# A change to a kernel

A Trainium2 kernel in raw Bass. Each change is traced through the code before it is run; then its result is given, and at the end why.

## The inputs

From the reference program:

~~~python
kernel_name = 'mk_seq_preln_d1_jaxref_r8_e08e81'
~~~

The reference program's inputs, by name, type and shape:

~~~text
L0_attn_x: float32 [4, 1024, 128]
L0_attn_w_in: float32 [128, 384]
L0_attn_w_gate: float32 [128, 256]
L0_attn_b_gate: float32 [256]
L0_attn_amplitudes: float32 [16, 21]
L0_attn_sharpness: float32 [16, 21]
L0_attn_offsets: float32 [16, 21]
L0_ffn_weight: float32 [128, 128]
L0_ffn_bias: float32 [128]
~~~

## The kernel

This version passes the check below. Parts that the changes do not touch are left out, as marked.

~~~python
from contextlib import ExitStack
import numpy as np
import concourse.bass as bass
from concourse import mybir
F32 = mybir.dt.float32
F16 = mybir.dt.float16
BF16 = mybir.dt.bfloat16
I32 = mybir.dt.int32
ALU = mybir.AluOpType
ACT = mybir.ActivationFunctionType
AX = mybir.AxisListType
B, S, D = 4, 1024, 128
H, KB = 16, 21
HD = D // H
P = 128
NTOK = B * S
NT = NTOK // P
TB = S // P
HALF = 512
PAIRS = H * KB
PG = 3
PP = PAIRS // PG
GN = 2 * S
# ... lines 24 to 26 left out
VW = 32
EPS = 1e-5
QSCALE = float(HD) ** -0.5
SAFE = 60.0
FP8_MAX = 448.0
DPG = 3
SETS = 4
LAG = 2
DPH = DPG * TB
def attention_block(nc, io, out):
    with ExitStack() as ctx:
        def sb(name, shape, dt):
            return ctx.enter_context(nc.sbuf_tensor(name, shape, dt))
        def sem(name):
            return ctx.enter_context(nc.semaphore(name))
        def dram(name, shape, dt):
            return nc.dram_tensor(name, shape, dt, kind="Internal").ap()
# ... lines 44 to 71 left out
        qb = [sb(f"qb{p}", [P, NTOK], F16) for p in range(2)]
        kb = [sb(f"kb{p}", [P, NTOK], F16) for p in range(2)]
# ... lines 74 to 85 left out
        split = sb("split", [P, 4, NTOK], F16)
        splitf = split[:, :, :].rearrange("p a c -> p (a c)").bitcast(F32)
        gauss = [t128[0][0:PP, :], t128[1][0:PP, :], o_sbs[0:PP, :, :].rearrange("p a c -> p (a c)")]
        ps = ctx.enter_context(nc.psum_tensor("ps", [P, 8, HALF], F32))
        def banks(a, n):
            return ps[:, a:a + n, :].rearrange("p a c -> p (a c)")
# ... lines 92 to 98 left out
        zeros = sb("zeros", [P, HALF], F16)
# ... lines 100 to 111 left out
        def chain(eng, ins):
            dve_count[0] += 1
            ins.then_inc(dve_done, 1)
            eng.wait_ge(dve_done, dve_count[0])
# ... lines 116 to 132 left out
        v_ready = sem("v_ready")
        qh_ready = sem("qh_ready")
        kh_ready = sem("kh_ready")
        v_copied = sem("v_copied")
        ql_ready = sem("ql_ready")
        kl_ready = sem("kl_ready")
        sq_ready = sem("sq_ready")
        sqk_ready = sem("sqk_ready")
# ... lines 141 to 143 left out
        gsum_ready = sem("gsum_ready")
        gh_ready = sem("gh_ready")
        gl_ready = sem("gl_ready")
        bnd_ready = sem("bnd_ready")
        bndT_ready = sem("bndT_ready")
        bndr_ready = sem("bndr_ready")
        bndt_ready = sem("bndt_ready")
        m_out = sem("m_out")
        bg_out = sem("bg_out")
        qk_out = sem("qk_out")
        g_out = sem("g_out")
        filled = sem("filled")
        hsel_ready = sem("hsel_ready")
        bg_ready = sem("bg_ready")
        head_in = [sem(f"head_in{p}") for p in range(2)]
        vst_in = sem("vst_in")
        groups_done = sem("groups_done")
        o_ready = [sem(f"o_ready{c}") for c in range(2)]
        o_stored = [sem(f"o_stored{p}") for p in range(2)]
        g_row = sem("g_row")
        g_stored = sem("g_stored")
        def tiles(b):
            return slice(b * TB, (b + 1) * TB)
        def cols(b):
            return slice(b * S, (b + 1) * S)
        def back(b):
            return slice(S - 1 + b * S, b * S - 1 if b else None, -1)
        def slice_of(t, h, rows, width):
            v = t[h, :]
            return bass.AP(tensor=v.tensor, offset=v.offset, ap=[[1, rows], [1, width]])
        def load_bias(eng, h, p, done):
            eng.dma_start(t128[p][:, 0:T128W], slice_of(g_dram, h, P, T128W)).then_inc(done, 16)
        def load_bias_parts(eng, h, p, done):
            eng.dma_start(t64[p][0:64, 0:T64W], slice_of(gh_dram, h, 64, T64W)).then_inc(done, 16)
            eng.dma_start(t64[p][64:P, 0:T64W], slice_of(gl_dram, h, 64, T64W)).then_inc(done, 16)
        def load_qk(eng, h, p, done):
            for rep in range(2):
                eng.dma_start(qb[p][16 * rep:16 * rep + 16, :],
                              q_dram.rearrange("a (h d) n -> h a d n", d=HD)[h]).then_inc(done, 16)
            for hl in range(2):
                for rep in range(2):
                    r = 16 * hl + 8 * rep
                    eng.dma_start(kb[p][r:r + 8, :],
                                  k_dram.rearrange("a (h d) n -> h a d n", d=HD)[h, hl]).then_inc(done, 16)
        def load_maxima(eng, h, p, done):
            eng.dma_start(qb[p][32:33, :], m_dram[h, :].rearrange("(a n) -> a n", a=1)).then_inc(done, 16)
        LOADS = 10
        LOADS_G = 7
        def copy_v(eng, h, p):
            eng.tensor_copy(vst[p][:, :, 0:HD], v_all[:, :, :].rearrange("p n (h d) -> p h n d", d=HD)[:, h])\
               .then_inc(vst_in, 1)
        x_t = io["x"].rearrange("b (n p) d -> p (b n) d", p=P)
        NEG1_PAIR = float(np.array([-1.0, -1.0], np.float16).view(np.float32)[0])
        fills = [[(zeros[:, :].bitcast(F32), 0.0), (minus_half[:, :], -0.5), (ones_row[:, :], 1.0), (bg_ones[:, :], 1.0)], []]
        for p in range(2):
            for t in (qb[p], kb[p]):
                fills[p].append((t[32:64, :].bitcast(F32), 0.0))
                fills[p].append((t[64:P, :].bitcast(F32), 0.0))
            fills[p].append((kb[p][32:33, :].bitcast(F32), NEG1_PAIR))
            fills[p].append((vst[p][:, :, :], 0.0))
            fills[p].append((vst[p][:, :, HD:HD + 1], 1.0))
        fills[1].append((rd[:, :], 1.0))
        FILLS0 = len(fills[0])
        FILLS = FILLS0 + len(fills[1])
        with nc.Block() as block:
            @block.sync
            def _(eng):
                def load_x(b):
                    eng.dma_start(x_sb[:, tiles(b), :], x_t[:, tiles(b), :]).then_inc(x_in[b], 16)
                load_x(0)
                with nc.allow_non_contiguous_dma(reason="336 parameters"):
                    for dst, name in ((off, "offsets"), (shp, "sharpness"), (amp, "amplitudes")):
                        eng.dma_start(dst[:, :], io[name].rearrange("h k -> (h k)")
                                      .rearrange("(g p) -> p g", p=PP)).then_inc(par_in, 16)
                load_x(1)
                eng.dma_start(rel, bass.AP(tensor=io["c_rel"].tensor, offset=0,
                                           ap=[[0, PP], [1, GN]])).then_inc(rel_in, 16)
                eng.dma_start(sel[:, :, :], io["c_sel"]).then_inc(sel_in, 16)
                eng.dma_start(hsel[:, :], io["c_hsel"]).then_inc(sel_in, 16)
                load_x(2)
                load_x(3)
                eng.dma_start(ident2[:, :], io["c_ident2"]).then_inc(consts_in, 16)
                eng.dma_start(bgate[:, :], io["b_gate"].rearrange("(a n) -> a n", a=1)).then_inc(consts_in, 16)
                eng.dma_start(wffn[:, :], io["w_ffn"]).then_inc(consts_in, 16)
                eng.dma_start(wgate[:, :], io["w_gate"]).then_inc(consts_in, 16)
                eng.dma_start(ffn_bias[:, :], bass.AP(tensor=io["ffn_bias"].tensor, offset=0,
                                                      ap=[[0, P], [1, D]])).then_inc(consts_in, 16)
                eng.wait_ge(filled, 1)
                eng.dma_start(m_dram.rearrange("h (a c) -> (h a) c", c=HALF), zeros[:, :]).then_inc(m_out, 16)
                def store_qk(b):
                    for ready, part, dst, hl in ((qh_ready, 0, q_dram, 0), (kh_ready, 2, k_dram, 0),
                                                 (ql_ready, 1, q_dram, 1), (kl_ready, 3, k_dram, 1)):
                        eng.wait_ge(ready, b + 1)
                        eng.dma_start(dst[hl, :, cols(b)], split[:, part, cols(b)]).then_inc(qk_out, 16)
                store_qk(0)
                store_qk(1)
                eng.wait_ge(gh_ready, 1)
                eng.wait_ge(gl_ready, 1)
                for src, dst in ((gv, g_dram), (gvh, gh_dram), (gvl, gl_dram)):
                    eng.dma_start(dst.rearrange("h (c n) -> c h n", n=HALF), src[:, :]).then_inc(g_out, 16)
                eng.wait_ge(filled, FILLS0)
                eng.wait_ge(m_out, 16)
                load_maxima(eng, 0, 0, head_in[0])
                eng.wait_ge(g_out, 16 * 3)
                load_bias(eng, 0, 0, head_in[0])
                load_bias_parts(eng, 0, 0, head_in[0])
                store_qk(B - 2)
                eng.wait_ge(bg_ready, 1)
                eng.dma_start(bg_dram.rearrange("(o a) c -> o a c", o=1), bg_parts[:, :, :]).then_inc(bg_out, 16)
                store_qk(B - 1)
                eng.wait_ge(bg_out, 16)
                eng.dma_start(bg_rows[:, :], bg_dram).then_inc(bg_out, 16)
                eng.wait_ge(qk_out, 16 * 4 * B)
                load_qk(eng, 0, 0, head_in[0])
                eng.wait_ge(bg_out, 32)
            @block.gpsimd
            def _(eng):
                count = [0]
                def fill(n):
                    for dst, value in fills[0][count[0]:count[0] + n]:
                        if count[0]:
                            eng.wait_ge(filled, count[0])
                        eng.memset(dst, value).then_inc(filled, 1)
                        count[0] += 1
                def inverse_std(b):
                    eng.wait_ge(filled, count[0])
                    eng.wait_ge(var_ready, b + 1)
                    eng.tensor_scalar(st[:, 1, tiles(b)], mv[:, tiles(b), 1], EPS, None, ALU.add)\
                       .then_inc(rstd_ready, 1)
                    eng.wait_ge(rstd_ready, 2 * b + 1)
                    eng.tensor_tensor(st[:, 0, tiles(b)], st[:, 1, tiles(b)], minus_half[:, tiles(b)], ALU.pow)\
                       .then_inc(rstd_ready, 1)
                def square(b, i, ready):
                    part = split[:, 2 * i, cols(b)]
                    eng.wait_ge(filled, count[0])
                    eng.wait_ge(ready, b + 1)
                    eng.tensor_tensor(sq[b][:, i, :], part, part, ALU.mult).then_inc(sq_ready, 1)
                fill(6)
                inverse_std(0)
                eng.wait_ge(rstd_ready, 2)
                fill(2)
                inverse_std(1)
                eng.wait_ge(rstd_ready, 4)
                fill(2)
                inverse_std(2)
                square(0, 0, qh_ready)
                eng.wait_ge(rstd_ready, 6)
                eng.wait_ge(sq_ready, 1)
                fill(1)
                square(0, 1, kh_ready)
                inverse_std(3)
                square(1, 0, qh_ready)
                eng.sem_inc(groups_done, SETS)
                eng.sem_inc(o_stored[0], 16 * B)
                eng.sem_inc(o_stored[1], 16 * B)
                eng.sem_inc(o_ready[0], 1)
                eng.sem_inc(o_ready[1], 1)
                eng.sem_inc(g_row, 1)
                eng.sem_inc(g_stored, 16)
                square(2, 0, qh_ready)
                square(3, 0, qh_ready)
                eng.wait_ge(v_copied, B)
                copy_v(eng, 0, 0)
            @block.scalar
            def _(eng):
                eng.dma_start(ident[:, :], io["c_ident"]).then_inc(ident_in, 16)
                eng.dma_start(win[:, :], io["w_in"]).then_inc(win_in, 16)
                def square(g):
                    if g == 0:
                        eng.wait_ge(rel_in, 16)
                        eng.wait_ge(par_ready, 1)
                    eng.activation(gauss[g], rel, ACT.Square, bias=noff[:, g:g + 1]).then_inc(square_ready, 1)
                def gaussian(g):
                    eng.wait_ge(square_ready, g + 1)
                    eng.activation(gauss[g], gauss[g], ACT.Exp, scale=nshp[:, g:g + 1]).then_inc(exp_ready, 1)
                def turn(b):
                    eng.wait_ge(xnT_ready, b + 1)
                    eng.activation(xT[:, cols(b)], banks(0, 2), ACT.Copy).then_inc(xT_ready, 1)
                def q_high(b):
                    eng.wait_ge(q_ready, b + 1)
                    eng.activation(split[:, 0, back(b)], banks(2, 2), ACT.Copy, scale=QSCALE).then_inc(qh_ready, 1)
                def k_high(b):
                    eng.wait_ge(k_ready, b + 1)
                    eng.activation(split[:, 2, cols(b)], banks(4, 2), ACT.Copy).then_inc(kh_ready, 1)
                def v_copy(b):
                    eng.wait_ge(v_ready, b + 1)
                    eng.activation(v_all[:, tiles(b), :].rearrange("p n d -> p (n d)"), banks(6, 2), ACT.Copy)\
                       .then_inc(v_copied, 1)
                def k_square(b):
                    eng.wait_ge(kh_ready, b + 1)
                    eng.activation(sq[b][:, 1, :], split[:, 2, cols(b)], ACT.Square).then_inc(sqk_ready, 1)
                for step, n in ((square, 0), (turn, 0), (square, 1), (square, 2), (q_high, 0), (gaussian, 0),
                                (turn, 1), (k_high, 0), (v_copy, 0), (gaussian, 1), (q_high, 1), (turn, 2),
                                (gaussian, 2), (k_high, 1), (q_high, 2), (turn, 3), (k_square, 1), (k_high, 2),
                                (v_copy, 1), (k_square, 2), (v_copy, 2), (q_high, 3), (k_high, 3),
                                (k_square, 3)):
                    step(n)
                v_copy(B - 1)
            @block.vector
            def _(eng):
                def stats_of(b):
                    eng.wait_ge(x_in[b], 16)
                    for n in range(b * TB, (b + 1) * TB):
                        last = eng.bn_stats(stats[:, n, :], x_sb[:, n, :])
                    last.then_inc(stats_ready, 1)
                def moments(b):
                    eng.wait_ge(stats_ready, b + 1)
                    for n in range(b * TB, (b + 1) * TB):
                        last = eng.bn_aggr(mv[:, n, :], stats[:, n, :])
                    last.then_inc(var_ready, 1)
                def normalise(b):
                    eng.wait_ge(rstd_ready, 2 * b + 2)
                    for n in range(b * TB, (b + 1) * TB):
                        last = eng.tensor_scalar(xn[:, n, :], x_sb[:, n, :], mv[:, n, 0:1],
                                                 st[:, 0, n:n + 1], ALU.subtract, ALU.mult)
                    last.then_inc(xn_ready, 1)
                def q_low(b):
                    eng.wait_ge(qh_ready, b + 1)
                    eng.scalar_tensor_tensor(out=split[:, 1, back(b)], in0=banks(2, 2), scalar=QSCALE,
                                             in1=split[:, 0, back(b)], op0=ALU.mult, op1=ALU.subtract)\
                       .then_inc(ql_ready, 1)
                def k_low(b):
                    eng.wait_ge(kh_ready, b + 1)
                    eng.tensor_tensor(split[:, 3, cols(b)], banks(4, 2), split[:, 2, cols(b)], ALU.subtract)\
                       .then_inc(kl_ready, 1)
                stats_of(0)
                moments(0)
# ... lines 371 to 425 left out
            def _(eng):
                def turn(b):
                    if b == 0:
                        eng.wait_ge(ident_in, 16)
                    eng.wait_ge(xn_ready, b + 1)
                    if b >= 1:
                        eng.wait_ge(xT_ready, b)
                    for n in range(TB):
                        last = eng.transpose(banks(0, 2)[:, n * P:(n + 1) * P], xn[:, b * TB + n, :], ident[:, :])
                    last.then_inc(xnT_ready, 1)
                def q_of(b):
                    eng.wait_ge(xT_ready, b + 1)
                    if b == 0:
                        eng.wait_ge(win_in, 16)
                    if b >= 1:
                        eng.wait_ge(ql_ready, b)
                    for c in range(2):
                        last = eng.matmul(ps[:, 2 + c, :], win[:, 2 * D:3 * D],
                                          xT[:, b * S + c * HALF:b * S + (c + 1) * HALF], start=True, stop=True)
                    last.then_inc(q_ready, 1)
                def k_of(b):
                    if b >= 1:
                        eng.wait_ge(kl_ready, b)
                    for c in range(2):
                        last = eng.matmul(ps[:, 4 + c, :], win[:, 0:D],
                                          xT[:, b * S + c * HALF:b * S + (c + 1) * HALF], start=True, stop=True)
                    last.then_inc(k_ready, 1)
                def v_of(b):
                    if b >= 1:
                        eng.wait_ge(v_copied, b)
                    for n in range(TB):
                        last = eng.matmul(banks(6, 2)[:, n * P:(n + 1) * P],
                                          xT[:, b * S + n * P:b * S + (n + 1) * P], win[:, D:2 * D],
                                          start=True, stop=True)
                    last.then_inc(v_ready, 1)
                def bias_vectors():
                    eng.wait_ge(sel_ready, 1)
                    eng.wait_ge(v_copied, 1)
                    for g in range(PG):
                        eng.wait_ge(exp_ready, g + 1)
                        for c in range(4):
                            last = eng.matmul(ps[32 * c:32 * c + 32, 6, :], sel[:, g, :],
                                              gauss[g][:, c * HALF:(c + 1) * HALF],
                                              start=(g == 0), stop=(g == PG - 1))
                    last.then_inc(gsum_ready, 1)
                def norms(i):
                    for c in range(2):
                        for b in range(B):
                            last = eng.matmul(ps[32 * b:32 * b + 32, 2 * i + c, :], hselb[:, :],
                                              sq[b][:, i, c * HALF:(c + 1) * HALF],
                                              start=True, stop=True)
                    last.then_inc(norm_ready, 1)
                eng.wait_ge(filled, 1)
                for _ in range(26):
                    eng.matmul(ps[:, 7, :], zeros[:, 0:P], zeros[:, :], start=True, stop=True)
                turn(0)
                q_of(0)
# ... lines 483 to 501 left out
                norms(0)
                eng.wait_ge(ql_ready, B)
                eng.wait_ge(sqk_ready, 3)
                norms(1)
                eng.wait_ge(bnd_ready, 1)
                eng.wait_ge(kl_ready, B)
                eng.transpose(ps[0:3, 4, 0:P], bnd[:, 0:3], ident[:, :]).then_inc(bndT_ready, 1)
                eng.wait_ge(bndr_ready, 1)
                eng.transpose(ps[0:1, 5, 0:3], bndr[0:3, :], ident[0:3, 0:3]).then_inc(bndt_ready, 1)
        m_sb = sb("m_sb", [P, NT], F32)
        m_row = sb("m_row", [NT, P], F16)
        g_loaded = sem("g_loaded")
        g_steps = sem("g_steps")
        g_scores = sem("g_scores")
        g_again = sem("g_again")
        g_summed = sem("g_summed")
        g_max = sem("g_max")
        g_turned = sem("g_turned")
        zsum = [pbuf[:, i, :] for i in range(2)]
        with nc.Block() as block:
            @block.sync
            def _(eng):
                f = eng.value_load(flag[0:1, 0:1], min_val=0, max_val=1)
                with eng.If(f == 1):
                    eng.wait_ge(head_in[0], 16 * LOADS)
                    with eng.Fori(0, H) as h:
                        eng.wait_ge(g_row, h + 1)
                        eng.sem_inc(g_steps, 1)
                        load_qk(eng, h, 0, g_loaded)
                        load_bias(eng, h, 0, g_loaded)
                        eng.wait_ge(g_row, h + 2)
                        eng.sem_inc(g_steps, 1)
                        eng.dma_start(m_dram[h, :].rearrange("(n p) -> n p", p=P), m_row[:, :])\
                           .then_inc(g_stored, 16)
                        eng.wait_ge(g_stored, h * 16 + 32)
                        eng.sem_inc(g_steps, 1)
                    load_qk(eng, 0, 0, g_again)
                    load_bias(eng, 0, 0, g_again)
                    load_maxima(eng, 0, 0, g_again)
                    eng.wait_ge(g_again, 16 * (LOADS_G + 1))
                    eng.sem_inc(g_steps, 1)
            @block.tensor
            def _(eng):
                f = eng.value_load(flag[0:1, 0:1], min_val=0, max_val=1)
                with eng.If(f == 1):
                    with eng.Fori(0, H) as h:
                        eng.wait_ge(g_loaded, h * (16 * LOADS_G) + 16 * LOADS_G)
                        for n in range(NT):
                            b = n // TB
                            if n >= 2:
                                eng.wait_ge(g_summed, h * NT + (n - 1))
                            for c in range(2):
                                last = eng.matmul(ps[:, 2 * (n % 2) + c, :], qb[0][0:32, n * P:(n + 1) * P],
                                                  kb[0][0:32, b * S + c * HALF:b * S + (c + 1) * HALF],
                                                  start=True, stop=True)
                            last.then_inc(g_scores, 1)
                        eng.wait_ge(g_max, h * NT + NT)
                        eng.transpose(ps[0:NT, 4, 0:P], m_sb[:, :], ident[:, :]).then_inc(g_turned, 1)
            @block.vector
            def _(eng):
                f = eng.value_load(flag[0:1, 0:1], min_val=0, max_val=1)
                with eng.If(f == 1):
                    with eng.Fori(0, H) as h:
                        for n in range(NT):
                            c0 = (n % TB) * P
                            eng.wait_ge(g_scores, h * NT + (n + 1))
                            eng.tensor_tensor(zsum[n % 2], banks(2 * (n % 2), 2), t128[0][:, c0:c0 + S],
                                              ALU.add).then_inc(g_summed, 1)
                            eng.wait_ge(g_summed, h * NT + (n + 1))
                            eng.tensor_reduce(m_sb[:, n:n + 1], zsum[n % 2], AX.X, ALU.max).then_inc(g_max, 1)
                        eng.wait_ge(g_turned, h + 1)
                        eng.wait_ge(g_stored, h * 16 + 16)
                        eng.tensor_copy(m_row[:, :], ps[0:NT, 4, 0:P]).then_inc(g_row, 1)
        queue_steps = sem("queue_steps")
        sd_ready = sem("sd_ready")
# ... lines 577 to 583 left out
        z_ready = sem("z_ready")
        p_ready = sem("p_ready")
        GPH = TB
        acc = banks(6, 2)
        def copy_half(eng, p, c):
            src, dst = ps[:, 6 + c, :], o_sb[p][:, S - 1 - c * HALF:(S - 1 - (c + 1) * HALF if c == 0 else None):-1]
            if c == 0:
                return eng.tensor_copy(dst, src)
            return eng.activation(dst, src, ACT.Copy)
        def settled(eng, s, value):
            eng.wait_ge(s, value)
            eng.sem_inc(queue_steps, 1)
        def slot(g, b):
            n = 4 * (g % SETS) + b
            return pbuf[:, n, :] if n < 8 else splitf[:, (n - 8) * S:(n - 7) * S]
        def unit(k):
            return 2 * (k % 2)
        def send_denominators(eng, p):
            eng.dma_start(dc[p][:, :], o_sb[p][HD:P:32, :]).then_inc(den_in[p], 16)
        def spread_inverses(eng, p):
            for b in range(B):
                r = r_dram[p, b]
                eng.dma_start(rd[32 * b:32 * b + HD, :],
                              bass.AP(tensor=r.tensor, offset=r.offset, ap=[[0, HD], [1, S]])).then_inc(rd_in, 16)
        with nc.Block() as block:
            @block.sync
            def _(eng):
                def load(h, p):
                    if not isinstance(h, int):
                        h = nc.s_assert_within(h, 0, H - 1, skip_runtime_bounds_check_because="the branches around it keep it in range")
                    load_qk(eng, h, p, head_in[p])
                    load_bias(eng, h, p, head_in[p])
                    load_bias_parts(eng, h, p, head_in[p])
                    load_maxima(eng, h, p, head_in[p])
                def normalise_and_store(h, p, before):
                    if not isinstance(h, int):
                        h = nc.s_assert_within(h, 0, H - 1, skip_runtime_bounds_check_because="the branches around it keep it in range")
                    send_denominators(eng, p)
                    settled(eng, inv_ready[p], before + 1)
                    eng.dma_start(r_dram[p].rearrange("b (j c) -> (b j) c", c=B * S // P), dc[p][:, :])\
                       .then_inc(inv_out[p], 16)
                    settled(eng, inv_out[p], before * 16 + 16)
                    spread_inverses(eng, p)
                    settled(eng, o_norm, h + 1)
                    for b in range(B):
                        eng.dma_start(o_dram[b].rearrange("h r n -> h r n")[h],
                                      o_sb[p][32 * b:32 * b + HD, :]).then_inc(o_stored[p], 16)
                eng.wait_ge(filled, FILLS)
                eng.sem_inc(queue_steps, 1)
                with eng.Fori(0, NH2) as i:
                    settled(eng, groups_done, i * (2 * GPH) + SETS)
                    load(i * 2 + 1, 1)
                    with eng.If(i > 0):
                        settled(eng, o_ready[0], i * 2 + 1)
                        settled(eng, o_ready[1], i * 2 + 1)
                        normalise_and_store(i * 2 - 1, 1, i - 1)
                    settled(eng, groups_done, i * (2 * GPH) + (GPH + SETS))
                    with eng.If(i < NH2 - 1):
                        load(i * 2 + 2, 0)
                    settled(eng, o_ready[0], i * 2 + 2)
                    settled(eng, o_ready[1], i * 2 + 2)
                    normalise_and_store(i * 2, 0, i)
            @block.gpsimd
            def _(eng):
                def in_range(h):
                    return nc.s_assert_within(
                        h, 0, H - 1, skip_runtime_bounds_check_because="the branches around it keep it in range")
                for n, (dst, value) in enumerate(fills[1]):
                    eng.wait_ge(filled, FILLS0 + n)
                    eng.memset(dst, value).then_inc(filled, 1)
                eng.wait_ge(filled, FILLS)
                eng.sem_inc(queue_steps, 1)
                with eng.Fori(0, NH2) as i:
                    settled(eng, groups_done, i * (2 * GPH) + SETS)
                    copy_v(eng, in_range(i * 2 + 1), 1)
                    with eng.If(i > 0):
                        settled(eng, rd_in, i * (2 * 16 * B))
                        eng.tensor_tensor(o_sb[1], o_sb[1], rd[:, :], ALU.mult).then_inc(o_norm, 1)
                    settled(eng, groups_done, i * (2 * GPH) + (GPH + SETS))
                    with eng.If(i < NH2 - 1):
                        copy_v(eng, in_range(i * 2 + 2), 0)
                    settled(eng, rd_in, i * (2 * 16 * B) + 16 * B)
                    eng.tensor_tensor(o_sb[0], o_sb[0], rd[:, :], ALU.mult).then_inc(o_norm, 1)
            @block.tensor
            def _(eng):
                def scores(i, g, b):
                    p, t = (g // GPH) % 2, g % GPH
                    by_vector = b < DPG
                    if b == 0 and t == 0:
                        eng.wait_ge(head_in[p], (i + (g // (2 * GPH))) * (16 * LOADS) + 16 * LOADS)
                    if by_vector:
                        k = DPG * g + b
# ... lines 676 to 690 left out
                    for c in range(2):
                        for m in range(2):
                            c0 = t * P + 64 * m + c * HALF
                            last = eng.matmul(ps[64 * m:64 * m + 64, u + c, :], ident2[:, :],
                                              t64[p][:, c0:c0 + HALF], start=False, stop=True,
                                              skip_group_check=True)
                    last.then_inc(sp_ready, 1)
                def products(i, g, c):
# ... lines 699 to 724 left out
                                    for b in steps:
                                        scores(i, g + LAG, b)
                            if c is not None:
                                products(i, g, c)
            @block.vector
            def _(eng):
                def add_bias(i, g, b):
                    p, t, k = (g // GPH) % 2, g % GPH, DPG * g + b
                    eng.wait_ge(sd_ready, i * (2 * DPH) + (k + 1))
                    if b == 0:
                        eng.wait_ge(groups_done, i * (2 * GPH) + (g + 1))
                    eng.tensor_tensor(slot(g, b), banks(unit(k), 2), t128[p][:, t * P:t * P + S],
                                      ALU.add).then_inc(z_ready, 1)
                with eng.Fori(0, NH2) as i:
                    for g in range(2 * GPH):
                        for b in range(DPG):
                            add_bias(i, g, b)
                            if b == 0 and g == LAG - 1:
                                with eng.If(i > 0):
                                    eng.wait_ge(half_done, i * 2)
                                    eng.wait_ge(o_stored[1], i * (16 * B))
                                    copy_half(eng, 1, 0).then_inc(o_ready[0], 1)
                            if b == 0 and g == GPH + LAG - 1:
                                eng.wait_ge(half_done, i * 2 + 1)
                                eng.wait_ge(o_stored[0], i * (16 * B) + 16 * B)
                                copy_half(eng, 0, 0).then_inc(o_ready[0], 1)
                        if g == LAG + 1:
                            with eng.If(i > 0):
                                eng.wait_ge(den_in[1], i * 16)
                                eng.reciprocal(dc[1][:, :], dc[1][:, :]).then_inc(inv_ready[1], 1)
                        if g == GPH + LAG + 1:
                            eng.wait_ge(den_in[0], i * 16 + 16)
                            eng.reciprocal(dc[0][:, :], dc[0][:, :]).then_inc(inv_ready[0], 1)
                eng.wait_ge(half_done, H)
                eng.wait_ge(o_stored[1], NH2 * 16 * B)
                copy_half(eng, 1, 0).then_inc(o_ready[0], 1)
            @block.scalar
            def _(eng):
                with eng.Fori(0, NH2) as i:
                    for g in range(2 * GPH):
                        for b in range(B):
                            buf = slot(g, b)
                            if b < DPG:
                                eng.wait_ge(z_ready, i * (2 * DPH) + (DPG * g + b + 1))
                                eng.activation(buf, buf, ACT.Exp).then_inc(p_ready, 1)
                            else:
                                eng.wait_ge(sp_ready, i * (2 * GPH) + (g + 1))
                                eng.wait_ge(groups_done, i * (2 * GPH) + (g + 1))
                                eng.activation(buf, banks(4, 2), ACT.Exp).then_inc(p_ready, 1)
                            if b == 0 and g == LAG - 1:
                                with eng.If(i > 0):
                                    eng.wait_ge(groups_done, i * (2 * GPH) + SETS)
                                    eng.wait_ge(o_stored[1], i * (16 * B))
                                    copy_half(eng, 1, 1).then_inc(o_ready[1], 1)
                            if b == 0 and g == GPH + LAG - 1:
                                eng.wait_ge(groups_done, i * (2 * GPH) + (GPH + SETS))
                                eng.wait_ge(o_stored[0], i * (16 * B) + 16 * B)
                                copy_half(eng, 0, 1).then_inc(o_ready[1], 1)
                eng.wait_ge(groups_done, H * GPH + SETS)
                eng.wait_ge(o_stored[1], NH2 * 16 * B)
                copy_half(eng, 1, 1).then_inc(o_ready[1], 1)
            num = [pbuf[:, b, :] for b in range(B)]
            PAIR = 2
            NP = NT // PAIR
            PB = NP // B
            gate = o_sbs[:, :, :].rearrange("p a (n c) -> p (a n) c", c=PAIR * D)
            NG = 8
            xn2 = splitf[:, 0:NTOK].rearrange("p (n d) -> p n d", d=D)
            xn2T = splitf[:, NTOK:2 * NTOK]
            expo = v_all[:, :, :].rearrange("p n d -> p (n d)")
            x8T = qb[0][:, :].bitcast(BF16)
            yb = kb[0][:, :].bitcast(BF16)
            w8T = sb("w8T", [P, D], BF16)
            wv = sb("wv", [P, D], F32)
# ... lines 799 to 802 left out
            NORM, TURN = 5, 7
            VT = 5
# ... lines 805 to 836 left out
            HT = TB // 2
            half = [slice(NT - TB, NT - HT), slice(NT - HT, NT)]
            @block.sync
            def _(eng):
                def load_num(b):
                    eng.dma_start(num[b][0:P - HD, :], o_dram[b, 0:H - 1]).then_inc(num_in[b], 16)
                eng.wait_ge(o_ready[0], H + 1)
                eng.wait_ge(o_ready[1], H + 1)
                send_denominators(eng, 1)
                eng.wait_ge(o_stored[0], 16 * B * (NH2 + 1))
                eng.wait_ge(o_stored[1], 16 * B * NH2)
                load_num(0)
                eng.wait_ge(inv_ready[1], NH2)
                eng.dma_start(r_dram[1].rearrange("b (j c) -> (b j) c", c=B * S // P), dc[1][:, :])\
                   .then_inc(inv_out[1], 16)
                load_num(1)
                eng.wait_ge(inv_out[1], 16 * NH2)
                r = r_dram[1]
                eng.dma_start(rd[:, :], bass.AP(tensor=r.tensor, offset=r.offset, ap=[[S, B], [0, P // B], [1, S]]))\
                   .then_inc(rd_in, 16)
                load_num(2)
                load_num(3)
                eng.wait_ge(o_norm, H)
                for b in range(B):
                    eng.dma_start(num[b][P - HD:P, :], o_sb[1][32 * b:32 * b + HD, :]).then_inc(num_in[b], 16)
                for b in range(B - 1):
                    eng.wait_ge(out_ready, b + 1)
                    eng.dma_start(out_t[:, tiles(b), :], x_sb[:, tiles(b), :]).then_inc(out_stored, 16)
                eng.wait_ge(outv_ready, 1)
                eng.dma_start(out_t[:, half[1], :], x_sb[:, half[1], :]).then_inc(out_stored, 16)
                eng.wait_ge(out_ready, B)
                eng.dma_start(out_t[:, half[0], :], x_sb[:, half[0], :]).then_inc(out_stored, 16)
                eng.wait_ge(out_stored, 16 * (B + 1))
            @block.gpsimd
            def _(eng):
                def residual(j):
                    eng.wait_ge(prod_ready, j + 1)
                    xs = x_sb[:, PAIR * j:PAIR * (j + 1), :].rearrange("p n d -> p (n d)")
                    eng.tensor_tensor(xs, xs, gate[:, j % NG, :], ALU.add).then_inc(x1_ready, 1)
                def inverse_std(b):
                    eng.wait_ge(var2_ready, b + 1)
                    eng.tensor_scalar(st[:, 1, tiles(b)], mv[:, tiles(b), 1], EPS, None, ALU.add)\
                       .then_inc(rstd2_ready, 1)
                    eng.wait_ge(rstd2_ready, 2 * b + 1)
                    eng.tensor_tensor(st[:, 0, tiles(b)], st[:, 1, tiles(b)], minus_half[:, tiles(b)], ALU.pow)\
                       .then_inc(rstd2_ready, 1)
                for j in range(NP + 3):
                    if j < NP:
                        residual(j)
                    if j >= PB + 2 and (j - PB - 2) % PB == 0:
                        inverse_std((j - PB - 2) // PB)
                def round_up(b):
                    eng.wait_ge(expo_ready, b + 1)
                    eng.tensor_tensor(xn2T[:, cols(b)], xn2T[:, cols(b)], expo[:, cols(b)], ALU.add)\
                       .then_inc(sum_ready, 1)
                def last_residual(t, c, ready):
                    eng.wait_ge(y_ready, ready)
                    xs = x_sb[:, t, :].rearrange("p n d -> p (n d)")
                    eng.tensor_tensor(xs, xs, yb[:, c], ALU.add).then_inc(out_ready, 1)
                for b in range(1, B):
                    round_up(b)
                for b in range(B - 1):
                    last_residual(tiles(b), cols(b), b + 1)
                last_residual(half[0], slice(NTOK - S, NTOK - S + S // 2), B)
            @block.tensor
            def _(eng):
                eng.transpose(ps[:, 4, 0:P], wffn[:, :], ident[:, :]).then_inc(wT_ps, 1)
                def spread_maximum(col, bank, n):
                    eng.wait_ge(amax_ready, n + 1)
                    eng.transpose(ps[0:1, bank, 0:P], amax[:, col:col + 1], ident[:, :]).then_inc(amaxT_ps, 1)
                    eng.wait_ge(srow_ready, n + 1)
                    eng.matmul(ps[:, bank, 256:258], ones_row[:, :], srow[:, 2 * n:2 * n + 2],
                               start=True, stop=True).then_inc(scol_ps, 1)
                spread_maximum(B + 1, 5, 0)
                eng.wait_ge(o_ready[0], H + 1)
                eng.wait_ge(o_ready[1], H + 1)
                def gate_products(j):
                    if j == 0:
                        eng.wait_ge(num_in[0], 32)
                    if j == PB:
                        for b in range(1, B):
                            eng.wait_ge(num_in[b], 32)
                    if j >= 4:
                        eng.wait_ge(prod_ready, j - 3)
                    for m in range(PAIR):
                        n = PAIR * j + m
                        dst = ps[:, j % 4, m * 2 * D:(m + 1) * 2 * D]
                        eng.matmul(dst, num[n // TB][:, (n % TB) * P:(n % TB + 1) * P], wgate[:, :],
                                   start=True, stop=False)
                        last = eng.matmul(dst, bg_ones[:, :], bg_rows[:, :], start=False, stop=True)
                    last.then_inc(gated, 1)
                def turn(b):
                    eng.wait_ge(xn2v_ready, b + 1)
                    eng.wait_ge(xn2s_ready, b + 1)
                    if b == 0:
                        eng.wait_ge(wv_ready, 1)
                        eng.wait_ge(scol_ready, 1)
                    if b >= 2:
                        eng.wait_ge(xn2T_ready, b - 1)
                    for n in range(TB):
                        last = eng.transpose(banks(4 + 2 * (b % 2), 2)[:, n * P:(n + 1) * P],
                                             xn2[:, b * TB + n, :], ident[:, :])
                    last.then_inc(xn2T_ps, 1)
                for j in range(NP):
                    gate_products(j)
                    if j >= PB - 1 + TURN and (j - PB + 1 - TURN) % PB == 0:
                        turn((j - PB + 1 - TURN) // PB)
                turn(B - 2)
                turn(B - 1)
                eng.wait_ge(prod_ready, NP)
                spread_maximum(B, 0, 1)
                eng.wait_ge(w8_ready, 1)
                for b in range(B):
                    eng.wait_ge(x8_ready, b + 1)
                    if b == 0:
                        eng.wait_ge(xn2T_ready, B)
                    if b >= 2:
                        eng.wait_ge(y_ready, b - 1)
                    for n in range(TB):
                        last = eng.matmul(banks(2 * (b % 2) + 4, 2)[:, n * D:(n + 1) * D],
                                          x8T[:, b * S + n * P:b * S + (n + 1) * P], w8T[:, :],
                                          start=True, stop=True)
                    last.then_inc(y_ps, 1)
            @block.scalar
            def _(eng):
                eng.wait_ge(scol_ready, 1)
                eng.activation(wv[:, :], ps[:, 4, 0:P], ACT.Copy, scale=scol[:, 2:3]).then_inc(wv_ready, 1)
                def sigmoid(j):
                    eng.wait_ge(gated, j + 1)
                    if j >= NG:
                        eng.wait_ge(x1_ready, j - NG + 1)
                    eng.activation(gate[:, j % NG, :].rearrange("p (m d) -> p m d", d=D),
                                   ps[:, j % 4, :].rearrange("p (m c) -> p m c", c=2 * D)[:, :, D:2 * D],
                                   ACT.Sigmoid).then_inc(sig_ready, 1)
                def normalise(b):
                    eng.wait_ge(shift_ready, b + 1)
                    for n in range(b * TB + VT, (b + 1) * TB):
                        last = eng.activation(xn2[:, n, :], x_sb[:, n, :], ACT.Identity,
                                              bias=shift[:, n:n + 1], scale=st[:, 0, n:n + 1])
                    last.then_inc(xn2s_ready, 1)
                def turn(b):
                    eng.wait_ge(xn2T_ps, b + 1)
                    eng.activation(xn2T[:, cols(b)], banks(4 + 2 * (b % 2), 2), ACT.Copy).then_inc(xn2T_ready, 1)
                for j in range(NP):
                    sigmoid(j)
                    if j >= PB - 1 + NORM and (j - PB + 1 - NORM) % PB == 0:
                        normalise((j - PB + 1 - NORM) // PB)
                    if j >= PB - 1 + TURN + 1 and (j - PB - TURN) % PB == 0:
                        turn((j - PB - TURN) // PB)
                normalise(B - 2)
                turn(B - 2)
                normalise(B - 1)
                turn(B - 1)
                eng.wait_ge(scol_ready, 2)
                for b in range(B):
                    eng.wait_ge(xn2T_ready, b + 1)
                    eng.activation(xn2T[:, cols(b)], xn2T[:, cols(b)], ACT.Copy, scale=scol[:, 0:1])\
                       .then_inc(xs_ready, 1)
            @block.vector
            def _(eng):
                def scales(col, bank, n):
                    s = srow[:, 2 * n:2 * n + 2]
                    eng.wait_ge(amaxT_ps, n + 1)
                    chain(eng, eng.tensor_reduce(srow[:, 4:5], ps[0:1, bank, 0:P], AX.X, ALU.max))
                    chain(eng, eng.tensor_scalar(srow[:, 4:5], srow[:, 4:5], 1e-12, None, ALU.max))
                    chain(eng, eng.reciprocal(srow[:, 4:5], srow[:, 4:5]))
                    chain(eng, eng.tensor_scalar(s[:, 0:1], srow[:, 4:5], FP8_MAX, FP8_MAX, ALU.mult, ALU.min))
                    eng.reciprocal(s[:, 1:2], s[:, 0:1]).then_inc(srow_ready, 1)
                    eng.wait_ge(scol_ps, n + 1)
                    eng.tensor_copy(scol[:, 2 - 2 * n:4 - 2 * n], ps[:, bank, 256:258]).then_inc(scol_ready, 1)
                def exponents(v, c):
                    chain(eng, eng.tensor_scalar(c.bitcast(I32), v.bitcast(I32), 0x7F800000, None,
                                                 ALU.bitwise_and))
                    return eng.tensor_scalar(c, c, 2.0 ** -6, 1.5 * 2.0 ** 20, ALU.max, ALU.mult)
                def held(dst, done):
                    eng.tensor_scalar(dst, dst, FP8_MAX, -FP8_MAX, ALU.min, ALU.max).then_inc(done, 1)
                eng.tensor_reduce(amax[:, B + 1:B + 2], wffn[:, :], AX.X, ALU.max, apply_absolute_value=True)\
                   .then_inc(amax_ready, 1)
# ... lines 1015 to 1024 left out
                def product(j):
                    eng.wait_ge(sig_ready, j + 1)
                    eng.tensor_tensor(gate[:, j % NG, :].rearrange("p (m d) -> p m d", d=D),
                                      ps[:, j % 4, :].rearrange("p (m c) -> p m c", c=2 * D)[:, :, 0:D],
                                      gate[:, j % NG, :].rearrange("p (m d) -> p m d", d=D),
                                      ALU.mult).then_inc(prod_ready, 1)
                def stats_of(j):
                    eng.wait_ge(x1_ready, j + 1)
                    for n in range(PAIR * j, PAIR * (j + 1)):
                        last = eng.bn_stats(stats[:, n, :], x_sb[:, n, :])
                    if (j + 1) % PB == 0:
                        chain(eng, last)
                        for n in range((j + 1) * PAIR - TB, (j + 1) * PAIR):
                            last = eng.bn_aggr(mv[:, n, :], stats[:, n, :])
                        last.then_inc(var2_ready, 1)
                def normalise(b):
                    eng.wait_ge(rstd2_ready, 2 * b + 2)
                    eng.scalar_tensor_tensor(out=shift[:, tiles(b)], in0=mv[:, tiles(b), 0], scalar=-1.0,
                                             in1=st[:, 0, tiles(b)], op0=ALU.mult, op1=ALU.mult)\
                       .then_inc(shift_ready, 1)
                    for n in range(b * TB, b * TB + VT):
                        last = eng.tensor_scalar(xn2[:, n, :], x_sb[:, n, :], mv[:, n, 0:1],
                                                 st[:, 0, n:n + 1], ALU.subtract, ALU.mult)
                    last.then_inc(xn2v_ready, 1)
                def largest(b):
                    eng.wait_ge(xn2v_ready, b + 1)
                    eng.wait_ge(xn2s_ready, b + 1)
                    return eng.tensor_reduce(amax[:, b:b + 1], xn2[:, tiles(b), :], AX.XY, ALU.max,
                                             apply_absolute_value=True)
# ... lines 1054 to 1069 left out
                def exponents_of(b):
                    eng.wait_ge(xs_ready, b + 1)
                    exponents(xn2T[:, cols(b)], expo[:, cols(b)]).then_inc(expo_ready, 1)
                def round_up(b):
                    eng.wait_ge(expo_ready, b + 1)
                    eng.tensor_tensor(xn2T[:, cols(b)], xn2T[:, cols(b)], expo[:, cols(b)], ALU.add)\
                       .then_inc(sumv_ready, 1)
                def round_down(b, summed, n):
                    eng.wait_ge(summed, n)
                    chain(eng, eng.tensor_tensor(x8T[:, cols(b)], xn2T[:, cols(b)], expo[:, cols(b)], ALU.subtract))
                    held(x8T[:, cols(b)], x8_ready)
                def finish(b, h=None):
                    n = TB if h is None else HT
                    n0 = 0 if h is None else h * HT
                    eng.wait_ge(y_ps, b + 1)
                    return eng.scalar_tensor_tensor(
                        out=yb[:, b * S + n0 * D:b * S + (n0 + n) * D].rearrange("p (n d) -> p n d", d=D),
                        in0=banks(2 * (b % 2) + 4, 2)[:, n0 * D:(n0 + n) * D].rearrange("p (n d) -> p n d", d=D),
                        scalar=scol[:, 3:4],
                        in1=bass.AP(tensor=ffn_bias[:, :].tensor, offset=ffn_bias[:, :].offset,
                                    ap=[list(ffn_bias[:, :].ap[0]), [0, n], [1, D]]),
                        op0=ALU.mult, op1=ALU.add)
# ... lines 1092 to 1107 left out
_INS = {"L0_attn_x": "x", "L0_attn_w_in": "w_in", "L0_attn_w_gate": "w_gate", "L0_attn_b_gate": "b_gate",
        "L0_attn_amplitudes": "amplitudes", "L0_attn_sharpness": "sharpness", "L0_attn_offsets": "offsets",
        "L0_ffn_weight": "w_ffn", "L0_ffn_bias": "ffn_bias"}
def kernel(**inputs):
# ... lines 1112 to 1126 left out
    for name, a in arrays.items():
        short = _INS[name[3:]] if name[3:] in _INS else name
        io[short] = nc.dram_tensor(name, a.shape, mybir.dt.from_np(a.dtype), kind="ExternalInput").ap()
    out = nc.dram_tensor("out_0", (B, S, D), F32, kind="ExternalOutput").ap()
# ... lines 1131 to 1134 left out
~~~

## The check

Each version is built for the chip and then run in the instruction-level simulator with its race detector on. The run must end, and the outputs must be finite and agree with the reference within bounds. A version can fail by a data race, a semaphore race, a deadlock, NaN or inf, wrong values, a read of memory that it has not written, or a refusal by the build. The simulator fills memory that was never written with NaN and refuses most reads of bytes that still belong to an earlier tile.

## Change 1, to the kernel above

~~~diff
--- before.py
+++ after.py
@@ -156,6 +156,7 @@
         hsel_ready = sem("hsel_ready")
         bg_ready = sem("bg_ready")
         head_in = [sem(f"head_in{p}") for p in range(2)]
+        first_in = sem("first_in")
         vst_in = sem("vst_in")
         groups_done = sem("groups_done")
         o_ready = [sem(f"o_ready{c}") for c in range(2)]
@@ -188,6 +189,7 @@
         def load_maxima(eng, h, p, done):
             eng.dma_start(qb[p][32:33, :], m_dram[h, :].rearrange("(a n) -> a n", a=1)).then_inc(done, 16)
         LOADS = 10
+        QK_LOADS = 6
         LOADS_G = 7
         def copy_v(eng, h, p):
             eng.tensor_copy(vst[p][:, :, 0:HD], v_all[:, :, :].rearrange("p n (h d) -> p h n d", d=HD)[:, h])\
@@ -250,12 +252,14 @@
                 store_qk(B - 2)
                 eng.wait_ge(bg_ready, 1)
                 eng.dma_start(bg_dram.rearrange("(o a) c -> o a c", o=1), bg_parts[:, :, :]).then_inc(bg_out, 16)
+                for ready, part, dst, rows in ((qh_ready, 0, qb[0], (0, 16)), (kh_ready, 2, kb[0], (0, 8)),
+                                               (ql_ready, 1, qb[0], (8, 24)), (kl_ready, 3, kb[0], (16, 24))):
+                    eng.wait_ge(ready, B)
+                    for r in rows:
+                        eng.dma_start(dst[r:r + HD, :], split[0:HD, part, :]).then_inc(first_in, 16)
                 store_qk(B - 1)
                 eng.wait_ge(bg_out, 16)
                 eng.dma_start(bg_rows[:, :], bg_dram).then_inc(bg_out, 16)
-                eng.wait_ge(qk_out, 16 * 4 * B)
-                load_qk(eng, 0, 0, head_in[0])
-                eng.wait_ge(bg_out, 32)
             @block.gpsimd
             def _(eng):
                 count = [0]
@@ -523,7 +527,9 @@
             def _(eng):
                 f = eng.value_load(flag[0:1, 0:1], min_val=0, max_val=1)
                 with eng.If(f == 1):
-                    eng.wait_ge(head_in[0], 16 * LOADS)
+                    eng.wait_ge(first_in, 16 * 8)
+                    eng.wait_ge(head_in[0], 16 * (LOADS - QK_LOADS))
+                    eng.wait_ge(qk_out, 16 * 4 * B)
                     with eng.Fori(0, H) as h:
                         eng.wait_ge(g_row, h + 1)
                         eng.sem_inc(g_steps, 1)
@@ -628,6 +634,10 @@
                     for b in range(B):
                         eng.dma_start(o_dram[b].rearrange("h r n -> h r n")[h],
                                       o_sb[p][32 * b:32 * b + HD, :]).then_inc(o_stored[p], 16)
+                eng.wait_ge(first_in, 16 * 8)
+                eng.sem_inc(head_in[0], 16 * QK_LOADS)
+                eng.wait_ge(qk_out, 16 * 4 * B)
+                eng.wait_ge(bg_out, 32)
                 eng.wait_ge(filled, FILLS)
                 eng.sem_inc(queue_steps, 1)
                 with eng.Fori(0, NH2) as i:
@@ -910,6 +920,8 @@
                 spread_maximum(B + 1, 5, 0)
                 eng.wait_ge(o_ready[0], H + 1)
                 eng.wait_ge(o_ready[1], H + 1)
+                for _ in range(36):
+                    eng.matmul(ps[:, 0, :], zeros[:, 0:P], zeros[:, :], start=True, stop=True)
                 def gate_products(j):
                     if j == 0:
                         eng.wait_ge(num_in[0], 32)
~~~

### Trace

1. The diff, hunk by hunk.
 - Adds semaphore `first_in`.
 - Adds `QK_LOADS = 6` beside `LOADS = 10`.
 - Block 1, sync: adds eight SBUF-to-SBUF DMAs from `split[0:HD, part, :]` into `qb[0]` and `kb[0]`, placed before `store_qk(B - 1)`. It drops `eng.wait_ge(qk_out, 16 * 4 * B)`, `load_qk(eng, 0, 0, head_in[0])` and `eng.wait_ge(bg_out, 32)`.
 - Flag block, sync: waits on `first_in` 128, `head_in[0]` 64 and `qk_out` 256 in place of `head_in[0]` 160.
 - Main block, sync: waits `first_in` 128, adds 96 to `head_in[0]`, then waits `qk_out` 256 and `bg_out` 32.
 - Tail, tensor: 36 matmuls of `zeros` into bank 0.

2. Do the eight DMAs give the old layout? `load_qk` for h=0 reads q as (a, d): rows 0-7 high, 8-15 low, and repeats at 16-31. The new q rows are high at 0 and 16, low at 8 and 24. For k the old rows are hl=0 at 0 and 8, hl=1 at 16 and 24; the new rows match. Parts 0, 1, 2, 3 are q high, q low, k high, k low, the same as in `store_qk`. Columns are copied unreversed in both. HD is 8, so each side is 8 x 4096 F16. The values agree.

3. Are the sources complete and the destinations free? Each part is preceded by a wait for its ready semaphore at B=4, so all four column blocks are written. The fills of `qb[0]` and `kb[0]` touch rows 32-127 only, and the maxima go to row 32; the new rows lie in 0-31. Their first reader is the tensor engine, behind `head_in[0]`. Source and destination are SBUF with equal dtype, so no cast is asked of the sync queue. Nothing wrong here.

4. Semaphore counts. On `head_in[0]`, maxima 16 + bias 16 + parts 32 give 64. The later `sem_inc` of 96 gives 160, which meets `16 * LOADS` only when all are in. The flag block's wait for 64 is for the whole sum issued by then, since the 96 comes only in the next block on the same engine. `first_in` gets 8 x 16 = 128, matching both waits. For head 2, the next load adds 160 and the tensor wait is 320. No wait can be met by a partial mixture.

5. Flag block. `load_qk` overwrites `qb[0]` rows 0-31 after `first_in` 128, and reads `q_dram` after `qk_out` 256. `load_bias` overwrites `t128[0]` after `head_in[0]` 64. These are covered on the path with flag 1.

6. The removed `bg_out` wait: who reads `bg_rows`? `gate_products` does in the tail. Its first trip waits `num_in[0]` 32, whose DMAs the sync engine issues after its moved `bg_out` 32 wait. The order runs through sync into `num_in`, so this read is covered.

7. The removed `qk_out` wait guarded two things. One is `q_dram`/`k_dram` read by later loads: `load(1, 1)` comes after the moved wait in the sync stream, so that part holds. The other is the reading of `split` by the stores. Who next writes `split`? `splitf` is the same storage as F32, 8192 words per partition, and `slot(g, b)` gives `splitf[:, (n - 8) * S:(n - 7) * S]` for n = 4*(g%4)+b at least 8.

8. First trips of the main block. g=0 uses n=0..3 and g=1 n=4..7, both in `pbuf`. g=2, b=0 has n=8, thus `splitf` words 0-1023, which are F16 part 0 columns 0-2047. b=1 has n=9, words 1024-2047, part 0 columns 2048-4095. `store_qk(3)` reads part 0 columns 3072-4095 across all 128 partitions. g=3, b=0 has n=12, words 4096-5119, in part 2. So the same bytes are written by the vector engine as `store_qk` reads.

9. Is that vector write ordered behind the stores? `add_bias(0, 2, 1)` waits `sd_ready` 8; the `groups_done` wait at b=0 needs 3, and gpsimd has already preset `groups_done` to SETS = 4, so it asks for no real group. `sd_ready` comes from the tensor engine, whose printed gate is `head_in[0]` at 160. That value is reached by `eng.sem_inc(head_in[0], 16 * QK_LOADS)`, which follows only `first_in` 128. The wait `eng.wait_ge(qk_out, 16 * 4 * B)` stands after this `sem_inc`, so it holds sync alone.

10. Could `first_in` stand for the stores? Its DMAs are issued before `store_qk(B - 1)`, so their completion says nothing about that later store. The Trainium skill page "DMA: Bandwidth & Descriptors" says that only the full semaphore count of a DMA means that all its data landed, and that completion is not FIFO per issuing engine. The earlier `store_qk(0..2)` are not covered either. With flag 0 the middle block skips its `qk_out` wait. The block boundary joins instruction streams; in the printed code no instruction before it on sync waits for `qk_out` any longer. The `queue_steps` increments are waited for nowhere in the printed lines.

11. Could another chain carry it? Parts of `scores` and `products` are left out; the printed chains through `z_ready`, `p_ready`, `vst_in` and `groups_done` start from tensor, vector, scalar and gpsimd work, none of which waits on `qk_out`. Before the change, sync passed `qk_out` 256 inside block 1, so every engine was behind the stores. That edge is gone.

12. Tail matmuls. Bank 0 was last read by the vector engine in `add_bias`; `o_ready[0]` at H+1 comes from the vector engine after all of these. `zeros` is written by fill 1 and, in the printed lines, by nothing later. F16 operands, [128,128] and [128,512], into one F32 bank are legal. `gate_products(0)` follows on the same engine with start=True, and PSUM writes by matmuls land in issue order. Covered.

13. Weighing. Layout, counts, `bg_rows` and the warm-up matmuls hold. The one opening is `split`: the stores of `store_qk` read it by DMA while the vector engine's writes to slots 8 and up, from g=2, are held back only by `first_in`. A detector that follows semaphore edges would find an unordered DMA read and vector write, even if in time the stores usually finish first. Values may well be right, so a data race is the forecast failure; the doubt is an ordering in left-out lines.

Verdict before the run: it fails with a data race (chance of passing: 17 in 100).

### Result

The version failed with a data race.

~~~text
RaceCondition: Single-core race (core 0)
WRITE(split) without proper synchronization with prior op READ(split) that updates qk_out to 144, but this WRITE only waited on qk_out >= 128. The prior op is SDMA packets on HWDGE queue of SP (qSPDynamicHW) engines 0,1,2,3,4,5,6,7,8,9,10,11,12,13,14,15 (#31 on engine 0).
Prior Instruction I-98 :  SP DMACopy wait:S[qh_ready]>=3 out=[dt.float16@q_scratch_set+2048:[[4096, 128], [1, 1024]]] in=[dt.float16@split_set+2048:[[16384, 128], [1, 1024]]] queue=qSPDynamicHW mode=Copy oob_is_err=True cce_op=AluOpType.bypass single_packet=False ant_dge_precooked=True  update:S[qk_out]+=16
Current Instruction I-2060 : DVE TensorTensor wait:S[sd_ready]>=R[DVE_tmp_2057] out=[dt.float32@split_set+1024:[[8192, 128], [1, 1024]]] in=[dt.float32@ps_set+1024:[[4096, 128], [1, 1024]], dt.float32@t128_0_set+256:[[2048, 128], [1, 1024]]] op=AluOpType.add  update:S[z_ready]++1
~~~

## Trying a fix

Steps 8 and 9 found it: I-2060 is `add_bias(0, 2, 1)`, writing split words 1024-2047; I-98 is `store_qk(2)` part 0, raising `qk_out` to 144 against a known 128. Vector must wait for `qk_out` 256 before g=2, which leaves the early head start intact.

~~~diff
--- before.py
+++ after.py
@@ -741,4 +741,6 @@
                 def add_bias(i, g, b):
                     p, t, k = (g // GPH) % 2, g % GPH, DPG * g + b
+                    if g == LAG and b == 0:
+                        eng.wait_ge(qk_out, 16 * 4 * B)
                     eng.wait_ge(sd_ready, i * (2 * DPH) + (k + 1))
                     if b == 0:
~~~

All sixteen stores total 256 and are issued in block 1, so the wait cannot deadlock. It precedes the first slot with n=8. Scalar reaches slot n=11 only after `z_ready` of g=2, b=0, so its direct write to `split` is covered too. Later trips pass at once, since `qk_out` stays at 256. The remaining risk is a second race hidden by this one, likely through storage shared in left-out lines. Chance of passing: 85 in 100.

The patched version passed the check.

The patched version passed the simulator's check, though it was not run on a chip. The patch cures the fault and keeps the early `head_in[0]` increment; only overlap of the stores with bias additions from g=2 on is given up. "Vector must wait" is too strong: moving the `sem_inc` below sync's `qk_out` wait would also order the writes. The only risk placed on left-out lines, a hidden race, did not appear.

## Why change 1 failed

The rule is that of the Trainium skill page "DMA: Bandwidth & Descriptors": the full completion count of a DMA shows that it is finished, and completion is not FIFO per issuing engine. Before the change, sync waited for `qk_out` 256 ahead of `load_qk(eng, 0, 0, head_in[0])`, so `head_in[0]` could not reach 160 before every store had landed.

On a chip a late store could read bias sums in place of q or k, and later heads load them from DRAM. The harm is possible, though no run shows it.

The trace in hindsight. The forecast was right, and steps 7 to 9 decided it.
Step 10 is false in "The earlier `store_qk(0..2)` are not covered either": the message credits the writer with `qk_out` 128, 8 x 16, so `store_qk(0)` and `store_qk(1)` are covered and `store_qk(2)` and `store_qk(3)` are open. The 128 fits ring order: on each SDMA engine a DMA's semaphore increment lands only after every earlier write from that engine, the increments of earlier stores included, and the bias loads into `t128[0]` and `t64[0]` are issued after `store_qk(1)`. The `first_in` DMAs follow `store_qk(2)`, but each moves only 8 partitions, so they need not share every ring with a store of 128 partitions.
Step 13 is false in "held back only by `first_in`", for the same 128. It also names only the vector engine, while scalar writes slot 11 directly. In the patched version that write follows vector's wait through `z_ready` of g=2, b=0.
Steps 9 and 11 rested on left-out lines of `scores` and `products`. The result settles that those lines do not supply the full 256.

To carry over. When a wait on a store's completion is moved below the increment that releases other engines, list every engine that later overwrites the stored buffer, aliases such as `splitf` included, and check that each still has an edge from the full count, or from the full count of a later DMA whose writes follow the store's reads in every ring that the store uses.
